# A change to a kernel

A Trainium2 kernel in raw Bass. Each change is traced through the code before it is run; then its result is given, and at the end why.

## The inputs

From the reference program:

~~~python
kernel_name = 'mk_xattn_ffn_d4_seqx_r8_f6e894'
~~~

The reference program's inputs, by name, type and shape:

~~~text
x: float32 [128, 64, 128]
ctx_1024: float32 [128, 64, 128]
mask_SxS2_bk1: bool [64, 64]
L0_xattn_Wq: float32 [128, 128]
L0_xattn_Wk: float32 [128, 128]
L0_xattn_Wv: float32 [128, 128]
L0_xattn_gru_wih: float32 [384, 128]
L0_xattn_gru_whh: float32 [384, 128]
L0_xattn_gru_bih: float32 [384]
L0_xattn_gru_bhh: float32 [384]
L0_xattn_slot_norm_w: float32 [128]
L0_xattn_input_norm_w: float32 [128]
L0_ffn_w_red: float32 [128, 16]
L0_ffn_wg: float32 [8, 16]
L0_ffn_w1: float32 [8, 128, 512]
L0_ffn_b1: float32 [8, 512]
L0_ffn_w2: float32 [8, 512, 128]
L0_ffn_b2: float32 [8, 128]
L1_xattn_Wq: float32 [128, 128]
L1_xattn_Wk: float32 [128, 128]
L1_xattn_Wv: float32 [128, 128]
L1_xattn_Wo: float32 [128, 128]
L1_xattn_q_norm_w: float32 [8]
L1_xattn_k_norm_w: float32 [8]
L1_ffn_gate_W: float32 [128, 4]
L1_ffn_gate_b: float32 [4]
L1_ffn_W1: float32 [4, 128, 128]
L1_ffn_b1: float32 [4, 128]
L1_ffn_g1: float32 [4, 128]
L1_ffn_be1: float32 [4, 128]
L1_ffn_W2: float32 [4, 128, 128]
L1_ffn_b2: float32 [4, 128]
L1_ffn_g2: float32 [4, 128]
L1_ffn_be2: float32 [4, 128]
L2_xattn_W_q: float32 [128, 128]
L2_xattn_b_q: float32 [128]
L2_xattn_W_k: float32 [128, 128]
L2_xattn_b_k: float32 [128]
L2_xattn_W_v: float32 [128, 128]
L2_xattn_b_v: float32 [128]
L2_xattn_W_o: float32 [128, 128]
L2_xattn_b_o: float32 [128]
L2_ffn_router_W: float32 [128, 8]
L2_ffn_router_b: float32 [8]
L2_ffn_W1: float32 [8, 128, 512]
L2_ffn_b1: float32 [8, 512]
L2_ffn_W2: float32 [8, 512, 128]
L2_ffn_b2: float32 [8, 128]
L3_xattn_Wq: float32 [128, 128]
L3_xattn_bq: float32 [128]
L3_xattn_Wk: float32 [128, 128]
L3_xattn_bk: float32 [128]
L3_xattn_Wv: float32 [128, 128]
L3_xattn_bv: float32 [128]
L3_ffn_gate_w: float32 [8, 128]
L3_ffn_gate_b: float32 [8]
L3_ffn_w1: float32 [8, 512, 128]
L3_ffn_b1: float32 [8, 512]
L3_ffn_w2: float32 [8, 128, 512]
L3_ffn_b2: float32 [8, 128]
~~~

## The kernel

This version passes the check below. Parts that the changes do not touch are left out, as marked.

~~~python
from contextlib import ExitStack
import numpy as np
import concourse.bass as bass
from concourse import mybir
F32 = mybir.dt.float32
I32 = mybir.dt.int32
U8 = mybir.dt.uint8
ALU = mybir.AluOpType
ACT = mybir.ActivationFunctionType
AX = mybir.AxisListType
D = 128
TOKENS = 8192
NT = 4
GROUP = NT * D
GROUPS = TOKENS // GROUP
S = 64
LN_EPS = 1e-5
RMS_EPS = 1e-6
def rows(dram, start, tiles=NT):
    return dram[bass.ds(start, tiles * D), :].rearrange("(t p) f -> p t f", p=D)
def at_start(i):
    return isinstance(i, int) and i == 0
def turns(eng, count, turn, last_apart=False):
    turn(0)
    with eng.Fori(1, count - 1 if last_apart else count) as i:
        turn(i)
    if last_apart:
        turn(count - 1, last=True)
class Space:
    def __init__(self, nc, ctx, phase):
        self.nc, self.ctx, self.phase, self.sems = nc, ctx, phase, []
# ... lines 32 to 35 left out
    def sb(self, name, shape, dt=F32):
        return self.ctx.enter_context(self.nc.sbuf_tensor(f"{self.phase}_{name}", shape, dt))
    def psum(self, name, shape):
        return self.ctx.enter_context(self.nc.psum_tensor(f"{self.phase}_{name}", shape, F32))
    def sem(self, name):
        self.sems.append(self.nc.alloc_semaphore(f"{self.phase}_{name}"))
        return self.sems[-1]
def slot_attention(nc, c, x_in, ctx_in, x_out):
    U = 2
    ROUNDS = 3
    SCALE = float(D) ** -0.5
    with ExitStack() as ctx:
# ... lines 48 to 52 left out
        ident, ones, pair_ones = m.sb("ident", [D, D]), m.sb("ones", [D, D]), m.sb("pair_ones", [D, D])
# ... lines 54 to 58 left out
        x_raw, c_raw = m.sb("x_raw", [D, U, NT, D]), m.sb("c_raw", [D, U, NT, D])
        stats, mv, mean = m.sb("stats", [D, U, 2 * NT, 6]), m.sb("mv", [D, U, 3, 2 * NT]), m.sb("mean", [D, U, 2 * NT])
        halves, quarters, per_row, eps = (m.sb(n, [D, 2 * NT]) for n in ("halves", "quarters", "per_row", "eps"))
        power, rstd = m.sb("power", [D, U, 2 * NT]), m.sb("rstd", [D, U, 2 * NT])
        xn, cn = m.sb("xn", [D, U, NT, D]), m.sb("cn", [D, U, NT, D])
# ... lines 64 to 73 left out
        x_res, x_new = m.sb("x_res", [D, U, NT, D]), m.sb("x_new", [D, U, NT, D])
        bank = m.psum("bank", [D, U, 4, GROUP])
        weights_in = m.sem("weights_in")
        pool_consts, dve_consts = m.sem("pool_consts"), m.sem("dve_consts")
# ... lines 78 to 88 left out
        block = ctx.enter_context(nc.Block())
        LOADS = 13
# ... lines 91 to 116 left out
        def _(pool):
# ... lines 118 to 122 left out
            def turn(i):
# ... lines 124 to 155 left out
        def _(act):
# ... lines 157 to 161 left out
            def turn(i):
# ... lines 163 to 204 left out
        def _(dve):
# ... lines 206 to 211 left out
            def turn(i):
# ... lines 213 to 226 left out
                for r in range(ROUNDS):
                    count = lambda u: (i * ROUNDS + r) * U + u + 1
# ... lines 229 to 235 left out
                    for u in range(U):
                        dve.wait_ge(s["scores_mm"], count(u))
                        dve.wait_ge(s["r_row_done"], count(u))
                        for b in range(2):
                            p = slice(S * b, S * b + S)
                            own = bank[p, u, 1].rearrange("p (t b q) -> p t b q", t=NT, b=2)[:, :, b]
# ... lines 242 to 286 left out
        def _(pe):
# ... lines 288 to 292 left out
            def turn(i):
# ... lines 294 to 314 left out
                for r in range(ROUNDS):
                    count = lambda u: (i * ROUNDS + r) * U + u + 1
# ... lines 317 to 349 left out
            turns(pe, GROUPS // U, turn)
E = 8
R_TILES = 16
R_STEPS = TOKENS // (R_TILES * D)
# ... lines 354 to 360 stand in the diff
    last.then_inc(s["stats_done"], 1)
    dve.wait_ge(s["stats_done"], k)
    nc.vector.tensor_tensor(parts[:, 0], stats[:, :, 1], stats[:, :, 4], ALU.add)
    nc.vector.tensor_tensor(parts[:, 1], stats[:, :, 1], stats[:, :, 4], ALU.subtract)
    nc.vector.tensor_tensor(parts[:, 2], stats[:, :, 2], stats[:, :, 5], ALU.add).then_inc(s["parts_done"], 1)
    dve.wait_ge(s["parts_done"], k)
    nc.vector.tensor_scalar(mean, parts[:, 0], 0.5, None, ALU.mult)
    nc.vector.tensor_tensor(parts[:, 1], parts[:, 1], parts[:, 1], ALU.mult)
# ... lines 369 to 375 stand in the diff
        ident, ones, before = m.sb("ident", [D, D]), m.sb("ones", [D, D]), m.sb("before", [D, D])
# ... lines 377 to 384 stand in the diff
        top, pick, prob, esum, posf, basef = (m.sb(n, [D, N]) for n in ("top", "pick", "prob", "esum", "posf", "basef"))
        tot, incl, base = (m.sb(n, [D, R_STEPS, E, T]) for n in ("tot", "incl", "base"))
        carry = m.sb("carry", [D, R_STEPS + 1, E])
# ... lines 388 to 409 stand in the diff
            for i in range(2):
# ... lines 411 to 439 stand in the diff
            if gate == "cosine":
                nc.gpsimd.memset(half8[:], 0.5).then_inc(pool_consts, 1)
# ... lines 442 to 458 stand in the diff
            if gate == "cosine":
                act.wait_ge(weights_in, 16 * LOADS)
                nc.scalar.activation(wsq[:], wg[:], ACT.Square, accum_out=wnorm[:]).then_inc(gates, 1)
            for i in range(R_STEPS):
                for g in range(T // 4):
                    act.wait_ge(s["turned"], i * (T // 4) + g + 1)
                    nc.scalar.activation(xnT[:, i % 2, g * 4 * D:(g + 1) * 4 * D], pT[:, g], ACT.Copy).then_inc(s["xnT_done"], 1)
                if weighted:
                    own = slice(i * T, (i + 1) * T)
                    act.wait_ge(s["shifted"], i + 1)
                    nc.scalar.activation(expo[:, own], expo[:, own], ACT.Exp).then_inc(s["exp_done"], 1)
        @block.vector
        def _(dve):
            dve.wait_ge(weights_in, 16 * LOADS)
            if gate == "cosine":
                dve.wait_ge(gates, 2)
                nc.vector.tensor_scalar(wnorm[:], wnorm[:], 1e-4, None, ALU.max).then_inc(gates, 1)
                dve.wait_ge(gates, 3)
                nc.vector.reciprocal(wnorm[:], wnorm[:]).then_inc(gates, 1)
                dve.wait_ge(gates, 4)
                nc.vector.tensor_scalar(wg[:], wg[:], wnorm[:], None, ALU.mult).then_inc(gates, 1)
                dve.wait_ge(gates, 6)
# ... lines 481 to 488 stand in the diff
                moments(nc, dve, raw[:, i % 2], T, stats[:, i % 2], parts[:, i % 2], mean[:, own], power[:, own], s, i + 1)
# ... lines 490 to 496 stand in the diff
                per_tile = lambda a: a.unsqueeze(2).broadcast_to([D, T, E])
                per_expert = lambda a: a.unsqueeze(1).broadcast_to([D, T, E])
                k = i + 1
                dve.wait_ge(s["logits_mm"], k)
                nc.vector.tensor_tensor(logit[:, own], pL[:, :T * E].rearrange("p (t e) -> p t e", t=T), per_expert(gb[:]), ALU.add).then_inc(s["logit_done"], 1)
                dve.wait_ge(s["logit_done"], k)
                nc.vector.tensor_reduce(top[:, own], logit[:, own], AX.X, ALU.max).then_inc(s["top_done"], 1)
# ... lines 504 to 510 left out
                nc.vector.tensor_reduce(pick[:, own], eq[:, own], AX.X, ALU.max).then_inc(s["pick_done"], 1)
                dve.wait_ge(s["pick_done"], k)
                nc.vector.tensor_tensor(hot[:, own], eq[:, own], per_tile(pick[:, own]), ALU.is_equal).then_inc(s["hot_done"], 1)
                dve.wait_ge(s["ranks_mm"], k)
                nc.vector.tensor_copy(tot[:, i], pS[:, :T * E].rearrange("p (t e) -> p e t", t=T)).then_inc(s["tot_done"], 1)
                dve.wait_ge(s["tot_done"], k)
                flat = lambda a: a.rearrange("p e t -> p (e t)")
# ... lines 518 to 530 stand in the diff
                    dve.wait_ge(s["esum_done"], k)
                    nc.vector.reciprocal(prob[:, own], esum[:, own]).then_inc(s["prob_done"], 1)
            for i in range(R_STEPS + 1):
                if i < R_STEPS:
# ... lines 535 to 537 left out
            NS = TOKENS // SLOT
            steps_done = [0]
            def step(ins):
# ... lines 541 to 560 stand in the diff
            if gate == "cosine":
                pe.wait_ge(gates, 5)
                nc.tensor.transpose(pW[:16, :E], wg[:], ident[:E, :E]).then_inc(gates, 1)
                pe.wait_ge(gates, 7)
                nc.tensor.matmul(pW[:, 16:16 + E], w_redT[:], wgT[:], start=True, stop=True).then_inc(gates, 1)
                pe.wait_ge(gate_done, 1)
            def logits(i):
                pe.wait_ge(s["norm_done"], i + 1)
                for g in range(T // 4):
# ... lines 570 to 576 stand in the diff
                for g in range(T // 4):
                    pe.wait_ge(s["xnT_done"], i * (T // 4) + g + 1)
                    for t in range(4 * g, 4 * g + 4):
                        last = nc.tensor.matmul(pL[:, t * E:(t + 1) * E], xnT[:, i % 2, t * D:(t + 1) * D], gw[:], start=True, stop=True)
                last.then_inc(s["logits_mm"], 1)
            def ranks(i):
# ... lines 583 to 587 left out
                nc.tensor.matmul(pS[:, :T * E], ones[:], hot_all, start=True, stop=True).then_inc(s["ranks_mm"], 1)
# ... lines 589 to 591 left out
def experts(nc, c, ph, xe, table_in, w, ye, gelu):
    RING = 4
    U = 2
    F = 4
# ... lines 596 to 605 stand in the diff
        x_loaded, w1_in, w2_in, saved = ([m.sem(f"{n}{r}") for r in range(RING)] for n in ("x_loaded", "w1_in", "w2_in", "saved"))
        s = {k: m.sem(k) for k in "turned xT_done hidden_mm act_done y_mm y_done".split()}
        block = ctx.enter_context(nc.Block())
        @block.sync
        def _(sp):
            sp.dma_start(tab[:], table_in).then_inc(tab_in, 16)
            sp.dma_start(ident[:], c["ident"]).then_inc(setup_in, 16)
            sp.wait_ge(tab_in, 16)
            def turn(i):
# ... lines 615 to 623 stand in the diff
                    sp.dma_start(b2[:, r], w[3][bass.ds(e, 1), :].broadcast_to([D, D])).then_inc(w2_in[r], 16)
            turns(sp, TURNS, turn)
        @block.gpsimd
        def _(pool):
            def turn(i):
# ... lines 629 to 638 stand in the diff
                act.wait_ge(s["turned"], k + 1)
                nc.scalar.activation(xT[:, u], pX[:, u, :SLOT], ACT.Copy).then_inc(s["xT_done"], 1)
            def turn(i, last=False):
                for r in range(RING):
                    k, u = i * RING + r, r % 2
                    act.wait_ge(w1_in[r], 32 * (i + 1))
                    for f in range(F):
                        act.wait_ge(s["hidden_mm"], k * F + (f | 1) + 1)
                        if f == 0 and not (last and r == RING - 1):
                            copy_turned(k + 1, 1 - u)
                        if gelu:
                            nc.scalar.activation(h[:, u, f], pH[:, u, f], ACT.Gelu, bias=b1[:, r, f:f + 1]).then_inc(s["act_done"], 1)
                        else:
                            nc.scalar.activation(h[:, u, f], pH[:, u, f], ACT.Relu, bias=b1[:, r, f:f + 1]).then_inc(s["act_done"], 1)
            copy_turned(0, 0)
            turns(act, TURNS, turn, True)
        @block.vector
        def _(dve):
# ... lines 657 to 665 stand in the diff
        @block.tensor
        def _(pe):
            pe.wait_ge(setup_in, 16)
            def turn_rows(i, r):
                k = i * RING + r
                pe.wait_ge(x_loaded[r], 16 * (i + 1))
# ... lines 672 to 678 stand in the diff
                pe.wait_ge(w1_in[r], 32 * (i + 1))
                pe.wait_ge(s["xT_done"], k + 1)
                for f in range(F):
                    if not (at_start(i) and r < 2):
                        pe.wait_ge(s["act_done"], (k - 2) * F + (f | 1) + 1)
                    nc.tensor.matmul(pH[:, u, f], w1[:, r, f * D:(f + 1) * D], xT[:, u], start=True, stop=True).then_inc(s["hidden_mm"], 1)
# ... lines 685 to 695 left out
            def turn(i, last=False):
                for r in range(RING):
                    if r < RING - 1:
                        turn_rows(i, r + 1)
                    elif not last:
                        turn_rows(i + 1, 0)
                    hidden(i, r)
                    if r:
                        second(i, r - 1)
                    elif not at_start(i):
                        second(i - 1, RING - 1)
# ... lines 707 to 710 left out
HD = D // H
B = GROUP // S
def attention(nc, c, ph, layer, x_in, ctx_in, w, x_out, combined):
    own_keys = layer == 3
    NS = 2 if own_keys else 1
    LEAD = 3 if layer == 2 else 2
    AHEAD = 1 if own_keys else 2
    RING = 2 * AHEAD
# ... lines 719 to 724 left out
    with ExitStack() as ctx:
        m = Space(nc, ctx, ph)
        ident, n_mask = m.sb("ident", [D, D]), m.sb("n_mask", [D, 8])
        wq, wk, wv = (m.sb(n, [D, D]) for n in ("wq", "wk", "wv"))
        minus_half = m.sb("minus_half", [D, NT])
        x_res, c_raw, xn = m.sb("x_res", [D, 2, NT, D]), m.sb("c_raw", [D, NT, D]), m.sb("xn", [D, NT, D])
        stats, parts = m.sb("stats", [D, NT, 6]), m.sb("parts", [D, 3, NT])
        mean, power, rstd = (m.sb(n, [D, NT]) for n in ("mean", "power", "rstd"))
        xT, cT = m.sb("xT", [D, GROUP]), m.sb("cT", [D, GROUP])
# ... lines 734 to 741 left out
        attn, x_new = m.sb("attn", [D, 2, NT, D]), m.sb("x_new", [D, NT, D])
        front = m.psum("front", [D, 2, GROUP])
        sc = m.psum("sc", [D, AHEAD, NS, 8 * S])
        turn = m.psum("turn", [D, NS, GROUP])
        pv = m.psum("pv", [D, 2, 512])
        loads = [(ident[:], c["ident"]), (n_mask[:], c["n_mask"]), (wq[:], w["q"]), (wk[:], w["k"]), (wv[:], w["v"])]
# ... lines 748 to 757 left out
        if rope:
            tab, wrow = m.sb("tab", [D, 4, HD]), m.sb("wrow", [D, 4, HD])
            qk, qs = m.sb("qk", [D, 2, NT * H, HD]), m.sb("qs", [D, 2, NT * H, HD])
            ssq, rr = m.sb("ssq", [D, 2, NT * H]), m.sb("rr", [D, 2, NT * H])
            loads += [(tab[:], c["rope"])]
            for k, v in enumerate(w["norm"]):
# ... lines 764 to 773 stand in the diff
        c_loaded, saved = m.sem("c_loaded"), m.sem("saved")
        s = {k: m.sem(k) for k in (
            "stats_done parts_done mean_done power_done rstd_done norm_done turned_x turned_c xT_done cT_done twice_done "
# ... lines 777 to 779 left out
        block = ctx.enter_context(nc.Block())
        LAST = GROUPS - 1
# ... lines 782 to 784 left out
        def schedule(eng, slot):
# ... lines 786 to 792 left out
            for p in range(2):
                for b in range(B):
                    slot(LAST - 1 + p, p, b, p == 0)
        @block.sync
        def _(sp):
            for dst, src in loads:
# ... lines 799 to 804 stand in the diff
            def store(j):
                sp.wait_ge(s["new_done"], j + 1)
                sp.dma_start(rows(x_out, j * GROUP), x_new[:]).then_inc(saved, 16)
            load(0, 0)
            def slot(j, p, b, more):
                if b == 0 and more and combined:
                    sp.wait_ge(y_used, j + 1)
                    load(j + 1, 1 - p)
                if b == 1 and project and not at_start(j):
                    store(j - 1)
                if b == 1 and more and not combined:
                    load(j + 1, 1 - p)
                if b == B - 1 and not project:
                    store(j)
            schedule(sp, slot)
            if project:
                store(LAST)
            sp.wait_ge(saved, 16 * GROUPS)
        @block.gpsimd
        def _(pool):
            nc.gpsimd.memset(minus_half[:], -0.5).then_inc(pool_consts, 1)
            nc.gpsimd.memset(qg[:], 0.0).then_inc(pool_consts, 1)
            nc.gpsimd.memset(vx[:], 0.0).then_inc(pool_consts, 1)
            pool.wait_ge(pool_consts, 3)
            for a in range(2):
# ... lines 830 to 846 stand in the diff
            def cosines(j):
                if rope:
                    pool.wait_ge(s["swapped"], j + 1)
# ... lines 850 to 852 left out
            def mask(j, p, b):
# ... lines 854 to 857 left out
                for src in range(NS):
                    last = nc.gpsimd.tensor_tensor(kn[:, b % 2, src], kT[:, p, src, b * S:(b + 1) * S].unsqueeze(1).broadcast_to([D, 8, S]),
                                                   n_mask[:].unsqueeze(2).broadcast_to([D, 8, S]), ALU.mult)
                last.then_inc(s["masked"], 1)
            def negate(j, p, b):
# ... lines 863 to 871 stand in the diff
                pool.wait_ge(dve_ready, 1)
            for b in range(LEAD):
                mask(0, 0, b + 1)
                negate(0, 0, b)
            def slot(j, p, b, more):
                if more or b + LEAD + 1 < B:
                    mask(*at(j, p, b + LEAD + 1))
                if more and b == TURN - 1:
                    rstd_of(j + 1)
                if more or b + LEAD < B:
# ... lines 882 to 889 stand in the diff
            act.wait_ge(weights_in, LOADS)
            act.wait_ge(dve_consts, 1)
            def turned(j):
                act.wait_ge(s["turned_x"], j + 1)
                nc.scalar.activation(xT[:], front[:, 0], ACT.Copy).then_inc(s["xT_done"], 1)
# ... lines 895 to 924 left out
            def roots(j):
                act.wait_ge(s["ssqeps_done"], j + 1)
                nc.scalar.activation(rr[:], ssq[:], ACT.Sqrt).then_inc(s["sqrt_done"], 1)
# ... lines 928 to 969 left out
        def _(dve):
# ... lines 971 to 981 left out
            dve.wait_ge(dve_consts, 1)
            dve.wait_ge(pool_consts, 5)
# ... lines 984 to 990 stand in the diff
                        last = nc.vector.scalar_tensor_tensor(x_res[:, p, t], y[:, t], prob[:, bass.ds(j * NT + t, 1)], x_raw[:, t], ALU.mult, ALU.add)
                    last.then_inc(y_used, 1)
                    dve.wait_ge(y_used, j + 1)
# ... lines 994 to 1132 left out
        def _(pe):
# ... lines 1134 to 1254 left out
def layernorm_experts(nc, c, ph, x_in, w, x_out):
    U = 2
    with ExitStack() as ctx:
        m = Space(nc, ctx, ph)
        ident, ones = m.sb("ident", [D, D]), m.sb("ones", [D, D])
# ... lines 1260 to 1265 left out
        x, xn, xT = m.sb("x", [D, U, NT, D]), m.sb("xn", [D, U, NT, D]), m.sb("xT", [D, U, GROUP])
        stats, parts = m.sb("stats", [D, U, NT, 6]), m.sb("parts", [D, U, 3, NT])
        mean, power, rstd = (m.sb(n, [D, U, NT]) for n in ("mean", "power", "rstd"))
# ... lines 1269 to 1274 left out
        mixed, x_new, x_sum = (m.sb(n, [D, U, NT, D]) for n in ("mixed", "x_new", "x_sum"))
        ln_eps = m.sb("ln_eps", [D, 1])
        bank = m.psum("bank", [D, U, 4, GROUP])
        loads = [(ident[:], c["ident"]), (ones[:], c["ones"]), (gw[:], w["gate_W"]), (gb[:], w["gate_b"].broadcast_to([D, E4])),
# ... lines 1279 to 1282 left out
        LOADS = 16 * len(loads)
        weights_in, pool_consts, mean_steps, b1_mm = (m.sem(n) for n in ("weights_in", "pool_consts", "mean_steps", "b1_mm"))
        x_loaded = [m.sem(f"x_loaded{u}") for u in range(U)]
        saved = [m.sem(f"saved{u}") for u in range(U)]
# ... lines 1287 to 1292 left out
        block = ctx.enter_context(nc.Block())
# ... lines 1294 to 1297 left out
        def _(sp):
            for u in range(U):
                sp.dma_start(x[:, u], rows(x_in, u * GROUP)).then_inc(x_loaded[u], 16)
            for dst, src in loads:
                sp.dma_start(dst, src).then_inc(weights_in, 16)
            def body(i, last=False):
                for u in range(U):
                    if not last:
                        sp.wait_ge(s["mixed_done"], (i * U + u) * NT + NT)
                        sp.dma_start(x[:, u], rows(x_in, (i + 1) * U * GROUP + u * GROUP)).then_inc(x_loaded[u], 16)
                for u in range(U):
                    sp.wait_ge(s["new_done"], i * U + u + 1)
                    sp.dma_start(rows(x_out, i * U * GROUP + u * GROUP), x_new[:, u]).then_inc(saved[u], 16)
            turns(sp, STEPS, body, True)
            for u in range(U):
                sp.wait_ge(saved[u], 16 * STEPS)
        @block.gpsimd
        def _(pool):
            nc.gpsimd.memset(minus_half[:], -0.5).then_inc(pool_consts, 1)
            nc.gpsimd.memset(euler[:], float(np.e)).then_inc(pool_consts, 1)
            pool.wait_ge(pool_consts, 2)
            pool.wait_ge(weights_in, LOADS)
            def turn(i):
                for u in range(U):
                    k = i * U + u + 1
                    pool.wait_ge(s["power_done"], k)
                    nc.gpsimd.tensor_tensor(rstd[:, u], power[:, u], minus_half[:], ALU.pow).then_inc(s["rstd_done"], 1)
                for u in range(U):
                    k = i * U + u + 1
                    pool.wait_ge(s["diff_done"], k)
                    nc.gpsimd.tensor_tensor(ratio[:, u], euler[:], ratio[:, u], ALU.pow).then_inc(s["ratio_done"], 1)
                for u in range(U):
                    for t in range(NT):
                        k = (i * U + u) * NT + t + 1
                        if t == 0:
                            pool.wait_ge(s["factor_done"], i * U + u + 1)
                        nc.gpsimd.tensor_tensor(y[:, u, t], y[:, u, t], ssq[:, u, t].unsqueeze(2).broadcast_to([D, E4, D]), ALU.mult).then_inc(s["weighed"], 1)
                        pool.wait_ge(s["weighed"], k)
                        nc.gpsimd.tensor_tensor(y[:, u, t], y[:, u, t], g2[:], ALU.mult).then_inc(s["gained"], 1)
            turns(pool, STEPS, turn)
        @block.scalar
        def _(act):
            act.wait_ge(mean_steps, 4)
            def turn(i):
# ... lines 1342 to 1371 left out
        def _(dve):
# ... lines 1373 to 1387 left out
            def turn(i):
# ... lines 1389 to 1469 left out
        def _(pe):
# ... lines 1471 to 1473 left out
            def turn(i):
# ... lines 1475 to 1507 left out
                for u in range(U):
# ... lines 1509 to 1513 left out
                    last.then_inc(s["share_turned"], 1)
                    pe.wait_ge(s["shareT_done"], k)
                    for t in range(NT):
# ... lines 1517 to 1585 stand in the diff
        freqs = np.float32(theta) ** (-np.arange(0, HD, 2, dtype=np.float32) / HD)
        angle = np.arange(S, dtype=np.float32)[:, None] * freqs[None, :]
        cos, sin = np.cos(angle), np.sin(angle)
# ... lines 1589 to 1591 left out
def constants():
    ar = np.arange
    return {
        "ident": np.eye(D, dtype=np.float32),
        "ones": np.ones((D, D), np.float32),
        "pair_ones": np.kron(np.eye(2, dtype=np.float32), np.ones((S, S), np.float32)),
        "pair_ident": np.tile(np.eye(S, dtype=np.float32), (2, 1)),
# ... lines 1599 to 1604 stand in the diff
        "zero_row": np.zeros((1, E), np.float32),
    }
def layout(a):
# ... lines 1608 to 1650 left out
~~~

## The check

Each version is built for the chip and then run in the instruction-level simulator with its race detector on. The run must end, and the outputs must be finite and agree with the reference within bounds. A version can fail by a data race, a semaphore race, a deadlock, NaN or inf, wrong values, a read of memory that it has not written, or a refusal by the build. The simulator fills memory that was never written with NaN and refuses most reads of bytes that still belong to an earlier tile.

## Change 1, to the kernel above

~~~diff
--- before.py
+++ after.py
@@ -354,7 +354,12 @@
 SLOT_TILES = 2
 SLOT = SLOT_TILES * D
 SLOTS = TOKENS // SLOT + E
-XE_ROWS = SLOTS * SLOT
+TABLE_STEPS = 13
+EXPERT_ROWS = TOKENS + SLOT
+IDLE = E * EXPERT_ROWS
+XE_ROWS = IDLE + SLOT
+XE_COLS = D + 1
+YE_ROWS = TOKENS + SLOT
 def moments(nc, dve, raw, tiles, stats, parts, mean, power, s, k):
     for t in range(tiles):
         last = nc.vector.bn_stats(stats[:, t], raw[:, t])
@@ -369,7 +374,7 @@
     nc.vector.tensor_scalar(parts[:, 2], parts[:, 2], 1.0 / D, LN_EPS, ALU.mult, ALU.add).then_inc(s["mean_done"], 1)
     dve.wait_ge(s["mean_done"], k)
     nc.vector.scalar_tensor_tensor(power, parts[:, 1], 0.25, parts[:, 2], ALU.mult, ALU.add).then_inc(s["power_done"], 1)
-def route(nc, c, ph, x_in, gate, xe, pos_out, prob_out, table_out, weighted, clear):
+def route(nc, c, ph, x_in, gate, xe, prob_out, table_out, weighted):
     with ExitStack() as ctx:
         m = Space(nc, ctx, ph)
         T, N = R_TILES, TOKENS // D
@@ -377,8 +382,9 @@
         gw, gb = m.sb("gw", [D, E]), m.sb("gb", [D, E])
         minus_half = m.sb("minus_half", [D, T])
         falling, restart = m.sb("falling", [D, E]), m.sb("restart", [D, E, T])
-        zeros = m.sb("zeros", [D, NT, D])
-        raw, xn, xnT = m.sb("raw", [D, 2, T, D]), m.sb("xn", [D, N, D]), m.sb("xnT", [D, 2, T * D])
+        idle = m.sb("idle", [D, SLOT_TILES, XE_COLS])
+        token_no = m.sb("token_no", [D, N + SLOT_TILES], I32)
+        raw, xn, xnT = m.sb("raw", [D, 2, T, D]), m.sb("xn", [D, N, XE_COLS]), m.sb("xnT", [D, 2, T * D])
         stats, parts = m.sb("stats", [D, 2, T, 6]), m.sb("parts", [D, 2, 3, T])
         mean, power, rstd = (m.sb(n, [D, N]) for n in ("mean", "power", "rstd"))
         logit, hot, eq, expo, rank = (m.sb(n, [D, N, E]) for n in ("logit", "hot", "eq", "expo", "rank"))
@@ -388,22 +394,22 @@
         pos = m.sb("pos", [D, N], I32)
         steps, slot_no = m.sb("steps", [D, TOKENS // SLOT]), m.sb("slot_no", [D, SLOTS])
         over, need = m.sb("over", [D, E, TOKENS // SLOT]), m.sb("need", [D, E])
-        cum, first = m.sb("cum", [D, E]), m.sb("first", [D, E])
-        past, tabf, tab = m.sb("past", [D, SLOTS, E]), m.sb("tabf", [D, SLOTS]), m.sb("tab", [D, SLOTS], I32)
+        cum, jump, count, end = m.sb("cum", [D, E]), m.sb("jump", [D, E]), m.sb("count", [D, E]), m.sb("end", [D, E], I32)
+        past, tabf, tab = m.sb("past", [D, 2, SLOTS, E]), m.sb("tabf", [D, 2, SLOTS]), m.sb("tab", [D, 2, SLOTS], I32)
         pT = m.psum("pT", [D, 4, 4 * D])
         pL, pR, pS, pW = (m.psum(n, [D, 512]) for n in ("pL", "pR", "pS", "pW"))
         weights_in, pool_consts, gate_done = m.sem("weights_in"), m.sem("pool_consts"), m.sem("gate_done")
-        gates, cleared, scattered, saved = m.sem("gate_steps"), m.sem("cleared"), m.sem("scattered"), m.sem("saved")
+        gates, scattered, saved = m.sem("gate_steps"), m.sem("scattered"), m.sem("saved")
         raw_in = [m.sem(f"raw_in{u}") for u in range(2)]
         s = {k: m.sem(k) for k in (
             "stats_done parts_done mean_done power_done rstd_done norm_done turned xnT_done logits_mm logit_done top_done "
             "eq_done eqw_done pick_done hot_done shifted exp_done esum_done prob_done ranks_mm tot_done incl_done base0_done "
-            "base_done rank_done carry_done table_step pos_done").split()}
-        LOADS = 8
+            "base_done rank_done own_rank_done posf_done numbered carry_done table_step pos_done").split()}
+        LOADS = 10
         if gate == "cosine":
             w_redT, wg, wgT = m.sb("w_redT", [16, D]), m.sb("wg", [E, 16]), m.sb("wgT", [16, E])
             wsq, wnorm, half8 = m.sb("wsq", [E, 16]), m.sb("wnorm", [E, 1]), m.sb("half8", [E, 1])
-            LOADS = 9
+            LOADS = 11
         block = ctx.enter_context(nc.Block())
         @block.sync
         def _(sp):
@@ -411,29 +417,28 @@
                 sp.dma_start(raw[:, i], rows(x_in, i * T * D, T)).then_inc(raw_in[i], 16)
             own = ((w_redT, c["L0_w_redT"]), (wg, c["L0_wg"])) if gate == "cosine" else ((gw, gate[0]),)
             for dst, src in own + ((ident, c["ident"]), (ones, c["ones"]), (before, c["before"]), (falling, c["falling"]),
-                                   (steps, c["steps"]), (slot_no, c["slot_no"])):
-                sp.dma_start(dst[:], src).then_inc(weights_in, 16)
+                                   (steps, c["steps"]), (slot_no, c["slot_no"]), (token_no, c["token_no"]), (carry[:, 0], c["expert_row"])):
+                sp.dma_start(dst if dst.__class__ is bass.AP else dst[:], src).then_inc(weights_in, 16)
             bias = c["zero_row"][0:1, :E] if gate == "cosine" else gate[1]
             sp.dma_start(gb[:], bias.broadcast_to([D, E])).then_inc(weights_in, 16)
             for i in range(2, R_STEPS):
                 sp.wait_ge(s["norm_done"], i - 1)
                 sp.dma_start(raw[:, i % 2], rows(x_in, i * T * D, T)).then_inc(raw_in[i % 2], 16)
-            if clear:
-                sp.wait_ge(pool_consts, 3)
-                for r in range(0, XE_ROWS, GROUP):
-                    sp.dma_start(rows(xe, r), zeros[:]).then_inc(cleared, 16)
-            sp.wait_ge(s["table_step"], 9)
-            sp.dma_start(table_out, tab[0:1]).then_inc(saved, 16)
-            sp.wait_ge(s["pos_done"], 1)
-            sp.dma_start(pos_out, pos[:]).then_inc(saved, 16)
             if weighted:
                 sp.wait_ge(s["prob_done"], R_STEPS)
                 sp.dma_start(prob_out, prob[:]).then_inc(saved, 16)
-            sp.wait_ge(saved, 48 if weighted else 32)
+            sp.wait_ge(s["table_step"], TABLE_STEPS)
+            sp.dma_start(table_out, tab[0:1].rearrange("p a n -> p (a n)")).then_inc(saved, 16)
+            sp.wait_ge(s["numbered"], 2)
+            for e in range(E):
+                behind = sp.value_load(end[0:1, e:e + 1], min_val=0, max_val=XE_ROWS - SLOT)
+                sp.dma_start(rows(xe, behind, SLOT_TILES), idle[:]).then_inc(saved, 16)
+            sp.dma_start(rows(xe, IDLE, SLOT_TILES), idle[:]).then_inc(saved, 16)
+            sp.wait_ge(saved, 16 * (E + (3 if weighted else 2)))
         @block.gpsimd
         def _(pool):
             nc.gpsimd.memset(minus_half[:], -0.5).then_inc(pool_consts, 1)
-            nc.gpsimd.memset(zeros[:], 0.0).then_inc(pool_consts, 1)
+            nc.gpsimd.memset(idle[:], 0.0).then_inc(pool_consts, 1)
             nc.gpsimd.memset(restart[:], 1.0).then_inc(pool_consts, 1)
             pool.wait_ge(pool_consts, 3)
             nc.gpsimd.memset(restart[:, :, 0:1], 0.0).then_inc(pool_consts, 1)
@@ -442,17 +447,22 @@
                 pool.wait_ge(pool_consts, 5)
                 pool.wait_ge(gates, 1)
                 nc.gpsimd.tensor_tensor(wnorm[:], wnorm[:], half8[:], ALU.pow).then_inc(gates, 1)
-            for i in range(R_STEPS):
+            def roots(i):
                 own = slice(i * T, (i + 1) * T)
                 pool.wait_ge(s["power_done"], i + 1)
                 nc.gpsimd.tensor_tensor(rstd[:, own], power[:, own], minus_half[:], ALU.pow).then_inc(s["rstd_done"], 1)
-            pool.wait_ge(s["norm_done"], R_STEPS)
-            pool.wait_ge(s["pos_done"], 1)
-            if clear:
-                pool.wait_ge(cleared, 16 * (XE_ROWS // GROUP))
-            for t in range(N):
-                pool.indirect_dma_start(out=xe, out_offset=bass.IndirectOffsetOnAxis(ap=pos[:, t:t + 1], axis=0),
-                                        in_=xn[:, t], in_offset=None).then_inc(scattered, 16)
+            def scatter(i):
+                pool.wait_ge(s["pos_done"], i + 1)
+                pool.wait_ge(s["norm_done"], i + 1)
+                pool.wait_ge(s["numbered"], 1)
+                for t in range(i * T, (i + 1) * T):
+                    pool.indirect_dma_start(out=xe, out_offset=bass.IndirectOffsetOnAxis(ap=pos[:, t:t + 1], axis=0),
+                                            in_=xn[:, t], in_offset=None).then_inc(scattered, 16)
+            for i in range(R_STEPS + 2):
+                if i < R_STEPS:
+                    roots(i)
+                if i > 1:
+                    scatter(i - 2)
             pool.wait_ge(scattered, 16 * N)
         @block.scalar
         def _(act):
@@ -481,8 +491,9 @@
                 nc.vector.tensor_copy(wgT[:], pW[:16, :E]).then_inc(gates, 1)
                 dve.wait_ge(gates, 8)
                 nc.vector.tensor_copy(gw[:], pW[:, 16:16 + E]).then_inc(gate_done, 1)
-            nc.vector.memset(carry[:, 0], 0.0).then_inc(s["carry_done"], 1)
             dve.wait_ge(pool_consts, 4)
+            nc.vector.tensor_copy(xn[:, :, D].bitcast(I32), token_no[:, :N]).then_inc(s["numbered"], 1)
+            nc.vector.tensor_copy(idle[:, :, D].bitcast(I32), token_no[:, N:]).then_inc(s["numbered"], 1)
             def normalise(i):
                 own = slice(i * T, (i + 1) * T)
                 dve.wait_ge(raw_in[i % 2], 16 * (i // 2 + 1))
@@ -490,7 +501,7 @@
                 dve.wait_ge(s["rstd_done"], i + 1)
                 for t in range(T):
                     a = i * T + t
-                    last = nc.vector.tensor_scalar(xn[:, a], raw[:, i % 2, t], mean[:, a:a + 1], rstd[:, a:a + 1], ALU.subtract, ALU.mult)
+                    last = nc.vector.tensor_scalar(xn[:, a, :D], raw[:, i % 2, t], mean[:, a:a + 1], rstd[:, a:a + 1], ALU.subtract, ALU.mult)
                 last.then_inc(s["norm_done"], 1)
             def choose(i):
                 own = slice(i * T, (i + 1) * T)
@@ -518,13 +529,20 @@
                 nc.vector.tensor_tensor_scan(flat(incl[:, i]), flat(restart[:]), flat(tot[:, i]), 0.0, ALU.mult, ALU.add).then_inc(s["incl_done"], 1)
                 dve.wait_ge(s["incl_done"], k)
                 nc.vector.tensor_tensor(base[:, i], incl[:, i], tot[:, i], ALU.subtract).then_inc(s["base0_done"], 1)
-                dve.wait_ge(s["carry_done"], k)
+                if i:
+                    dve.wait_ge(s["carry_done"], i)
                 nc.vector.tensor_tensor(carry[:, i + 1], carry[:, i], incl[:, i, :, T - 1], ALU.add).then_inc(s["carry_done"], 1)
                 dve.wait_ge(s["base0_done"], k)
                 nc.vector.tensor_tensor(base[:, i], base[:, i], carry[:, i].unsqueeze(2).broadcast_to([D, E, T]), ALU.add).then_inc(s["base_done"], 1)
                 dve.wait_ge(s["base_done"], k)
                 nc.vector.tensor_tensor(rank[:, own], pR[:, :T * E].rearrange("p (t e) -> p t e", t=T),
                                         base[:, i].rearrange("p e t -> p t e"), ALU.add).then_inc(s["rank_done"], 1)
+                dve.wait_ge(s["rank_done"], k)
+                nc.vector.tensor_tensor(rank[:, own], rank[:, own], hot[:, own], ALU.mult).then_inc(s["own_rank_done"], 1)
+                dve.wait_ge(s["own_rank_done"], k)
+                nc.vector.tensor_reduce(posf[:, own], rank[:, own], AX.X, ALU.add).then_inc(s["posf_done"], 1)
+                dve.wait_ge(s["posf_done"], k)
+                nc.vector.tensor_copy(pos[:, own], posf[:, own]).then_inc(s["pos_done"], 1)
                 if weighted:
                     dve.wait_ge(s["exp_done"], k)
                     nc.vector.tensor_reduce(esum[:, own], expo[:, own], AX.X, ALU.add).then_inc(s["esum_done"], 1)
@@ -541,20 +559,21 @@
                 steps_done[0] += 1
                 ins.then_inc(s["table_step"], 1)
                 dve.wait_ge(s["table_step"], steps_done[0])
-            dve.wait_ge(s["carry_done"], R_STEPS + 1)
-            step(nc.vector.tensor_tensor(over[:], carry[:, R_STEPS].unsqueeze(2).broadcast_to([D, E, NS]), steps[:].unsqueeze(1).broadcast_to([D, E, NS]), ALU.is_gt))
+            per_slot = lambda a: a[:].unsqueeze(1).broadcast_to([D, SLOTS, E])
+            dve.wait_ge(s["carry_done"], R_STEPS)
+            step(nc.vector.tensor_copy(end[:], carry[:, R_STEPS]))
+            step(nc.vector.tensor_tensor(count[:], carry[:, R_STEPS], carry[:, 0], ALU.subtract))
+            step(nc.vector.tensor_tensor(over[:], count[:].unsqueeze(2).broadcast_to([D, E, NS]), steps[:].unsqueeze(1).broadcast_to([D, E, NS]), ALU.is_gt))
             step(nc.vector.tensor_reduce(need[:], over[:], AX.X, ALU.add))
             step(nc.vector.tensor_tensor_scan(cum[:], ones[:, :E], need[:], 0.0, ALU.mult, ALU.add))
-            step(nc.vector.tensor_tensor(past[:], slot_no[:].unsqueeze(2).broadcast_to([D, SLOTS, E]), cum[:].unsqueeze(1).broadcast_to([D, SLOTS, E]), ALU.is_ge))
-            step(nc.vector.tensor_tensor(first[:], cum[:], need[:], ALU.subtract))
-            step(nc.vector.tensor_scalar(first[:], first[:], float(SLOT), None, ALU.mult))
+            step(nc.vector.tensor_scalar(jump[:], need[:], -float(SLOT), float(EXPERT_ROWS), ALU.mult, ALU.add))
+            step(nc.vector.tensor_tensor(past[:, 0], slot_no[:].unsqueeze(2).broadcast_to([D, SLOTS, E]), per_slot(cum), ALU.is_ge))
+            step(nc.vector.tensor_tensor(past[:, 1], past[:, 0], per_slot(jump), ALU.mult))
             step(nc.vector.tensor_reduce(tabf[:], past[:], AX.X, ALU.add))
-            step(nc.vector.tensor_scalar(tabf[:], tabf[:], float(E - 1), None, ALU.min))
+            step(nc.vector.tensor_scalar(tabf[:, 0], tabf[:, 0], float(E - 1), None, ALU.min))
+            step(nc.vector.scalar_tensor_tensor(tabf[:, 1], slot_no[:], float(SLOT), tabf[:, 1], ALU.mult, ALU.add))
+            step(nc.vector.tensor_scalar(tabf[:, 1], tabf[:, 1], float(IDLE), None, ALU.min))
             step(nc.vector.tensor_copy(tab[:], tabf[:]))
-            step(nc.vector.tensor_tensor(rank[:], rank[:], first[:].unsqueeze(1).broadcast_to([D, N, E]), ALU.add))
-            step(nc.vector.tensor_tensor(rank[:], rank[:], hot[:], ALU.mult))
-            step(nc.vector.tensor_reduce(posf[:], rank[:], AX.X, ALU.add))
-            nc.vector.tensor_copy(pos[:], posf[:]).then_inc(s["pos_done"], 1)
         @block.tensor
         def _(pe):
             pe.wait_ge(weights_in, 16 * LOADS)
@@ -570,7 +589,7 @@
                     if i:
                         pe.wait_ge(s["xnT_done"], (i - 1) * (T // 4) + g + 1)
                     for t in range(4):
-                        last = nc.tensor.transpose(pT[:, g, t * D:(t + 1) * D], xn[:, i * T + g * 4 + t], ident[:])
+                        last = nc.tensor.transpose(pT[:, g, t * D:(t + 1) * D], xn[:, i * T + g * 4 + t, :D], ident[:])
                     last.then_inc(s["turned"], 1)
                 if i:
                     pe.wait_ge(s["logit_done"], i)
@@ -596,10 +615,11 @@
     TURNS = SLOTS // RING
     with ExitStack() as ctx:
         m = Space(nc, ctx, ph)
-        ident, tab = m.sb("ident", [D, D]), m.sb("tab", [1, SLOTS], I32)
+        ident, tab = m.sb("ident", [D, D]), m.sb("tab", [1, 2 * SLOTS], I32)
         w1, w2 = m.sb("w1", [D, RING, F * D]), m.sb("w2", [D, RING, F * D])
         b1, b2 = m.sb("b1", [D, RING, F]), m.sb("b2", [D, RING, D])
-        x, xT = m.sb("x", [D, RING, SLOT_TILES, D]), m.sb("xT", [D, U, SLOT])
+        x, xT = m.sb("x", [D, RING, SLOT_TILES, XE_COLS]), m.sb("xT", [D, U, SLOT])
+        token = m.sb("token", [D, RING, SLOT_TILES], I32)
         h, y = m.sb("h", [D, U, F, SLOT]), m.sb("y", [D, RING, SLOT_TILES, D])
         pX, pH, pY = m.psum("pX", [D, U, 512]), m.psum("pH", [D, U, F, SLOT]), m.psum("pY", [D, U, 512])
         setup_in, tab_in, store_turn = m.sem("setup_in"), m.sem("tab_in"), m.sem("store_turn")
@@ -615,9 +635,10 @@
                 for r in range(RING):
                     k = i * RING + r
                     e = sp.value_load(tab[0:1, bass.ds(k, 1)], min_val=0, max_val=E - 1)
+                    first_row = sp.value_load(tab[0:1, bass.ds(k + SLOTS, 1)], min_val=0, max_val=IDLE)
                     if not at_start(i):
                         sp.wait_ge(s["y_done"], k - RING + 1)
-                    sp.dma_start(x[:, r], rows(xe, k * SLOT, SLOT_TILES)).then_inc(x_loaded[r], 16)
+                    sp.dma_start(x[:, r], rows(xe, first_row, SLOT_TILES)).then_inc(x_loaded[r], 16)
                     sp.dma_start(w1[:, r], w[0][bass.ds(e * D, D), :]).then_inc(w1_in[r], 16)
                     sp.dma_start(b1[:, r], w[1][bass.ds(e * D, D), :]).then_inc(w1_in[r], 16)
                     sp.dma_start(w2[:, r], w[2][bass.ds(e * D, D), :]).then_inc(w2_in[r], 16)
@@ -629,10 +650,12 @@
                 for r in range(RING):
                     pool.wait_ge(s["y_done"], i * RING + r + 1)
                     pool.sem_inc(store_turn, 1)
-                    pool.dma_start(rows(ye, (i * RING + r) * SLOT, SLOT_TILES), y[:, r]).then_inc(saved[r], 16)
+                    for t in range(SLOT_TILES):
+                        pool.indirect_dma_start(out=ye, out_offset=bass.IndirectOffsetOnAxis(ap=token[:, r, t:t + 1], axis=0),
+                                                in_=y[:, r, t], in_offset=None).then_inc(saved[r], 16)
             turns(pool, TURNS, turn)
             for r in range(RING):
-                pool.wait_ge(saved[r], 16 * TURNS)
+                pool.wait_ge(saved[r], 16 * SLOT_TILES * TURNS)
         @block.scalar
         def _(act):
             def copy_turned(k, u):
@@ -657,9 +680,12 @@
             def turn(i):
                 for r in range(RING):
                     k = i * RING + r
+                    dve.wait_ge(x_loaded[r], 16 * (i + 1))
+                    dve.wait_ge(w2_in[r], 32 * (i + 1))
                     dve.wait_ge(s["y_mm"], k + 1)
                     if not at_start(i):
-                        dve.wait_ge(saved[r], 16 * i)
+                        dve.wait_ge(saved[r], 16 * SLOT_TILES * i)
+                    nc.vector.tensor_copy(token[:, r], x[:, r, :, D].bitcast(I32))
                     nc.vector.tensor_tensor(y[:, r], pY[:, r % 2, :SLOT].rearrange("p (t f) -> p t f", t=SLOT_TILES),
                                             b2[:, r].unsqueeze(1).broadcast_to([D, SLOT_TILES, D]), ALU.add).then_inc(s["y_done"], 1)
             turns(dve, TURNS, turn)
@@ -672,7 +698,7 @@
                 if not (at_start(i) and r < 2):
                     pe.wait_ge(s["xT_done"], k - 1)
                 for t in range(SLOT_TILES):
-                    last = nc.tensor.transpose(pX[:, r % 2, t * D:(t + 1) * D], x[:, r, t], ident[:])
+                    last = nc.tensor.transpose(pX[:, r % 2, t * D:(t + 1) * D], x[:, r, t, :D], ident[:])
                 last.then_inc(s["turned"], 1)
             def hidden(i, r):
                 k, u = i * RING + r, r % 2
@@ -764,10 +790,10 @@
                 loads += [(wrow[:, 2 * k], v.broadcast_to([D, HD]))]
                 loads += [(wrow[:, 2 * k + 1, a:a + HD // 2], v[:, HD // 2 - a:HD - a].broadcast_to([D, HD // 2])) for a in (0, HD // 2)]
         if combined:
-            pos, prob = m.sb("pos", [D, TOKENS // D], I32), m.sb("prob", [D, TOKENS // D])
-            pos_now, y, x_raw = m.sb("pos_now", [D, NT], I32), m.sb("y", [D, NT, D]), m.sb("x_raw", [D, NT, D])
-            loads += [(pos[:], combined[1]), (prob[:], combined[2])]
-            pos_step, pos_turn, y_in, y_used = m.sem("pos_step"), m.sem("pos_turn"), m.sem("y_in"), m.sem("y_used")
+            prob = m.sb("prob", [D, TOKENS // D])
+            y, x_raw = m.sb("y", [D, NT, D]), m.sb("x_raw", [D, NT, D])
+            loads += [(prob[:], combined[1])]
+            y_in, y_used = m.sem("y_in"), m.sem("y_used")
         LOADS = 16 * len(loads)
         weights_in, pool_consts, dve_consts, dve_ready = (m.sem(n) for n in ("weights_in", "pool_consts", "dve_consts", "dve_ready"))
         x_loaded = [m.sem(f"x_loaded{p}") for p in range(2)]
@@ -799,6 +825,8 @@
                 sp.dma_start(dst, src).then_inc(weights_in, 16)
             def load(j, p):
                 sp.dma_start(x_raw[:] if combined else x_res[:, p], rows(x_in, j * GROUP)).then_inc(x_loaded[p], 16)
+                if combined:
+                    sp.dma_start(y[:], rows(combined[0], j * GROUP)).then_inc(y_in, 16)
                 if not at_start(j):
                     sp.wait_ge(s["turned_c"], j)
                 sp.dma_start(c_raw[:], rows(ctx_in, j * GROUP)).then_inc(c_loaded, 16)
@@ -830,17 +858,6 @@
                 nc.gpsimd.memset(vx[a * S:a * S + S, :, :, :, :, a, HD:].rearrange("p x s b n o -> p (x s b n) o"), 1.0).then_inc(pool_consts, 1)
             pool.wait_ge(weights_in, LOADS)
             pool.wait_ge(pool_consts, 5)
-            def gather(j):
-                if not combined:
-                    return
-                nc.gpsimd.tensor_copy(pos_now[:], pos[:, bass.ds(j * NT, NT)]).then_inc(pos_step, 1)
-                pool.wait_ge(pos_step, j + 1)
-                if not at_start(j):
-                    pool.wait_ge(y_used, j)
-                pool.sem_inc(pos_turn, 1)
-                for t in range(NT):
-                    pool.indirect_dma_start(out=y[:, t], out_offset=None, in_=combined[0],
-                                            in_offset=bass.IndirectOffsetOnAxis(ap=pos_now[:, t:t + 1], axis=0)).then_inc(y_in, 16)
             def rstd_of(j):
                 pool.wait_ge(s["power_done"], j + 1)
                 nc.gpsimd.tensor_tensor(rstd[:], power[:], minus_half[:], ALU.pow).then_inc(s["rstd_done"], 1)
@@ -863,9 +880,7 @@
                 if layer == 2:
                     pool.wait_ge(s["kept"], j * B + b + 1)
                     nc.gpsimd.tensor_tensor(e[:, b % RING, 0], e[:, b % RING, 0], neg[:].unsqueeze(1).broadcast_to([D, 8, S]), ALU.add).then_inc(s["negated"], 1)
-            gather(0)
             rstd_of(0)
-            gather(1)
             cosines(0)
             mask(0, 0, 0)
             if layer == 2:
@@ -882,8 +897,6 @@
                     negate(*at(j, p, b + LEAD))
                 if more and b == 4:
                     cosines(j + 1)
-                if more and b == 3 and not (isinstance(j, int) and j + 2 > LAST):
-                    gather(j + 2)
             schedule(pool, slot)
         @block.scalar
         def _(act):
@@ -984,7 +997,7 @@
             def mean_variance(j, p):
                 dve.wait_ge(x_loaded[p], 16 * ((j - p) // 2 + 1) if isinstance(j, int) else 8 * (j - p) + 16)
                 if combined:
-                    dve.wait_ge(y_in, 16 * NT * (j + 1))
+                    dve.wait_ge(y_in, 16 * (j + 1))
                     if not isinstance(j, int) or j > 1:
                         dve.wait_ge(s["new_done"], j - 1)
                     for t in range(NT):
@@ -1517,69 +1530,62 @@
                         last = nc.tensor.matmul(bank[:, u, 1, t * D:(t + 1) * D], shareT[:, u, t * D:(t + 1) * D], be2[:], start=True, stop=True)
                     last.then_inc(s["offset_mm"], 1)
             turns(pe, STEPS, turn)
-def combine(nc, ph, x_in, ye, pos_in, x_out):
+def combine(nc, ph, x_in, ye, x_out):
     RING = 4
     with ExitStack() as ctx:
         m = Space(nc, ctx, ph)
-        pos = m.sb("pos", [D, TOKENS // D], I32)
-        x, y, x_new = (m.sb(n, [D, RING, NT, D]) for n in ("x", "y", "x_new"))
-        pos_loaded, added = m.sem("pos_loaded"), m.sem("added")
-        x_loaded, gathered, saved = ([m.sem(f"{n}{r}") for r in range(RING)] for n in ("x_loaded", "gathered", "saved"))
+        x, y = (m.sb(n, [D, RING, NT, D]) for n in ("x", "y"))
+        added = m.sem("added")
+        loaded, saved = ([m.sem(f"{n}{r}") for r in range(RING)] for n in ("loaded", "saved"))
         block = ctx.enter_context(nc.Block())
+        TURNS = GROUPS // RING
         @block.sync
         def _(sp):
-            sp.dma_start(pos[:], pos_in).then_inc(pos_loaded, 16)
-            for g in range(GROUPS):
-                if g >= RING:
-                    sp.wait_ge(added, g - RING + 1)
-                sp.dma_start(x[:, g % RING], rows(x_in, g * GROUP)).then_inc(x_loaded[g % RING], 16)
-        @block.gpsimd
-        def _(pool):
-            pool.wait_ge(pos_loaded, 16)
-            for g in range(GROUPS):
-                if g >= RING:
-                    pool.wait_ge(added, g - RING + 1)
-                for t in range(NT):
-                    pool.indirect_dma_start(out=y[:, g % RING, t], out_offset=None, in_=ye,
-                                            in_offset=bass.IndirectOffsetOnAxis(ap=pos[:, g * NT + t:g * NT + t + 1], axis=0)).then_inc(gathered[g % RING], 16)
+            def turn(i):
+                for r in range(RING):
+                    if not at_start(i):
+                        sp.wait_ge(saved[r], 16 * i)
+                    sp.dma_start(x[:, r], rows(x_in, (i * RING + r) * GROUP)).then_inc(loaded[r], 16)
+                    sp.dma_start(y[:, r], rows(ye, (i * RING + r) * GROUP)).then_inc(loaded[r], 16)
+            turns(sp, TURNS, turn)
         @block.vector
         def _(dve):
-            for g in range(GROUPS):
-                r, turn = g % RING, g // RING + 1
-                dve.wait_ge(x_loaded[r], 16 * turn)
-                dve.wait_ge(gathered[r], 16 * NT * turn)
-                if turn > 1:
-                    dve.wait_ge(saved[r], 16 * (turn - 1))
-                nc.vector.tensor_tensor(x_new[:, r], y[:, r], x[:, r], ALU.add).then_inc(added, 1)
+            def turn(i):
+                for r in range(RING):
+                    dve.wait_ge(loaded[r], 32 * (i + 1))
+                    nc.vector.tensor_tensor(x[:, r], y[:, r], x[:, r], ALU.add).then_inc(added, 1)
+            turns(dve, TURNS, turn)
         @block.scalar
         def _(act):
-            for g in range(GROUPS):
-                act.wait_ge(added, g + 1)
-                act.dma_start(rows(x_out, g * GROUP), x_new[:, g % RING]).then_inc(saved[g % RING], 16)
+            def turn(i):
+                for r in range(RING):
+                    act.wait_ge(added, i * RING + r + 1)
+                    act.dma_start(rows(x_out, (i * RING + r) * GROUP), x[:, r]).then_inc(saved[r], 16)
+            turns(act, TURNS, turn)
             for r in range(RING):
-                act.wait_ge(saved[r], 16 * (GROUPS // RING))
+                act.wait_ge(saved[r], 16 * TURNS)
 def build(nc, t, x, out):
     def scratch(name, shape, dt=F32):
         return nc.dram_tensor(name, shape, dt).ap()
     x1, x2, x3, x4, x5, x6 = (scratch(f"x_{n}", (TOKENS, D)) for n in range(1, 7))
-    xe, ye = scratch("expert_in", (XE_ROWS, D)), scratch("expert_out", (XE_ROWS, D))
-    pos, prob, table = scratch("pos", (D, TOKENS // D), I32), scratch("prob", (D, TOKENS // D)), scratch("table", (1, SLOTS), I32)
+    xe, ye = scratch("expert_in", (XE_ROWS, XE_COLS)), scratch("expert_out", (YE_ROWS, D))
+    prob, table = scratch("prob", (D, TOKENS // D)), scratch("table", (1, 2 * SLOTS), I32)
     part = lambda prefix: {k[len(prefix):]: v for k, v in t.items() if k.startswith(prefix)}
     expert = lambda prefix: [t[prefix + k] for k in ("w1", "b1", "w2", "b2")]
     slot_attention(nc, t, x, t["ctx"], x1)
-    route(nc, t, "route0", x1, "cosine", xe, pos, prob, table, True, True)
+    route(nc, t, "route0", x1, "cosine", xe, prob, table, True)
     experts(nc, t, "experts0", xe, table, expert("L0f_"), ye, True)
     w = part("L1a_")
     w["norm"] = (w["qn"], w["kn"])
-    attention(nc, t, "att1", 1, x1, t["ctx"], w, x2, (ye, pos, prob))
+    attention(nc, t, "att1", 1, x1, t["ctx"], w, x2, (ye, prob))
     layernorm_experts(nc, t, "lnx1", x2, part("L1f_"), x3)
     attention(nc, t, "att2", 2, x3, t["ctx"], part("L2a_"), x4, None)
-    route(nc, t, "route2", x4, (t["L2f_gw"], t["L2f_gb"]), xe, pos, prob, table, True, False)
+    route(nc, t, "route2", x4, (t["L2f_gw"], t["L2f_gb"]), xe, prob, table, True)
     experts(nc, t, "experts2", xe, table, expert("L2f_"), ye, False)
-    attention(nc, t, "att3", 3, x4, t["ctx"], part("L3a_"), x5, (ye, pos, prob))
-    route(nc, t, "route3", x5, (t["L3f_gw"], t["L3f_gb"]), xe, pos, prob, table, False, False)
+    attention(nc, t, "att3", 3, x4, t["ctx"], part("L3a_"), x5, (ye, prob))
+    route(nc, t, "route3", x5, (t["L3f_gw"], t["L3f_gb"]), xe, prob, table, False)
     experts(nc, t, "experts3", xe, table, expert("L3f_"), ye, False)
-    combine(nc, "combine3", x5, ye, pos, out)
+    combine(nc, "combine3", x5, ye, out)
 def rope_tables():
     out = np.zeros((D, 4, HD), np.float32)
     for k, (theta, scale) in enumerate(((32.0, HD ** -0.5), (1000.0, 1.0))):
@@ -1599,6 +1605,8 @@
         "before": np.triu(np.ones((D, D), np.float32), 1),
         "falling": np.tile(ar(E, 0, -1, dtype=np.float32), (D, 1)),
         "steps": np.tile(ar(TOKENS // SLOT, dtype=np.float32) * SLOT, (D, 1)),
+        "token_no": (np.arange(TOKENS // D + SLOT_TILES)[None] * D + np.arange(D)[:, None]).astype(np.int32),
+        "expert_row": np.tile(ar(E, dtype=np.float32) * EXPERT_ROWS, (D, 1)),
         "slot_no": np.tile(ar(SLOTS, dtype=np.float32), (D, 1)),
         "n_mask": (((ar(D) // HD) % 8)[:, None] == ar(8)[None]).astype(np.float32),
         "rope": rope_tables(),
~~~

### Trace

**Step 1. The hunks in order.**
- Constants: `EXPERT_ROWS = 8192 + 256 = 8448`, `IDLE = 67584`, `XE_ROWS = 67840`, `XE_COLS = 129`, `YE_ROWS = 8448`. `SLOTS` stays 40.
- `route` buffers: `idle`, `token_no`, `end`, `jump`, `count` are new. `xn` is 129 wide, and `past`, `tabf`, `tab` are doubled. `zeros`, `first` and `cleared` go. New semaphores: `numbered`, `own_rank_done`, `posf_done`.
- `route` sync: two more loads, no clear, nine idle stores to `xe`, new `saved` total.
- `route` pool: scatters are interleaved with `roots`.
- `route` vector: token column, `carry[:, 0]` from DMA, `pos` per step, 13 table steps.
- `experts`: `first_row`, a `token` buffer, and indirect stores to `ye`.
- `attention`: the gather becomes a plain load on sync.
- `combine`: looped, in place, no gather.
- `build` and constants: shapes and arguments.

**Step 2. Load counts in `route`.** Without cosine: `gw`, ident, ones, before, falling, steps, slot_no, token_no, `carry[:, 0]` and `gb` make 10. Cosine has two own loads, so 11. Both match `LOADS`. Vector waits `weights_in` at 16*LOADS before it reads `token_no` or `carry[:, 0]`.

**Step 3. Who writes column D of `xn` and `idle`?** `idle` is zeroed by pool, and vector waits `pool_consts` 4 before writing its column. `numbered` 1 covers `xn`, 2 covers `idle`. Both increments come from one FIFO engine. Scatter waits 1, sync waits 2. The int32 copies hold at most 8447, below 2^24, so they are exact. The normalise step writes only `:D`.

**Step 4. Carry and position.** At i=0 the wait is skipped and `carry[:, 0]` comes from the load. At i=1 the wait is 1, at i=3 it is 3, and the total is 4, as `dve.wait_ge(s["carry_done"], R_STEPS)` asks. `rank` waits `rank_done` k, is masked by `hot` under `own_rank_done`, reduced under `posf_done`, then copied to `pos`. The base includes e*8448, so a token of expert 2 with rank 5 gets 16901. Every value is below 2^24.

**Step 5. Can pool deadlock?** The order is roots 0, roots 1, roots 2, scatter 0, roots 3, scatter 1, scatter 2, scatter 3. Scatter 0 needs `pos_done` 1. The vector loop makes `R_STEPS + 1` trips, with lines 535 to 537 left out. A lag of one trip puts step 0's positions before normalise 2, which needs roots 2 and not roots 3. Scatter 1 similarly has roots 3 issued before it. No cycle is visible.

**Step 6. Table arithmetic.** Steps: end, count, over, need, cum, jump, past0, past1, reduce, min, fused, min, copy. That is 13, equal to `TABLE_STEPS`. For need = [4,5,...], slot 5: cum0=4 is passed, so the row is 5*256 + 8448 - 1024 = 8704 = 8448 + 256, the second block of expert 1. A slot past the last cum gives at least 67584 and is clamped to `IDLE`. `tab[0:1]` flattened is 80 wide, as `table` is.

**Step 7. Are all rows of a slot written?** A partial slot ends at most 255 rows after `end[e]`. Sync writes 256 idle rows from `end[e]`. The region holds 8192+256 rows, so it cannot enter the next expert. Scatter targets stop at end-1, so sync stores and pool scatters touch disjoint bytes although nothing orders them. `saved` totals: E + 1 idle + table + prob = E+3, or E+2. These agree.

**Step 8. `experts`, vector side.** `x_loaded[r]` at 16*(i+1) precedes the token copy. Sync refills x only after `y_done`, incremented by the add behind the copy on the same FIFO queue. `token[:, r]` is rewritten after `saved[r]` reaches 32*i, which is two DMAs of 16 per turn. At i=1 that is 32, the full set. The final wait is 16*2*10 = 320. Register use on sync grows by one `value_load` per slot. The register allocator is not shown, so a refusal there cannot be established.

**Step 9. Indirect stores to `ye`: can two name the same row?** Real tokens appear once each. Idle rows carry `token_no[:, N:]`, which is 8192 + t*128 + p. Take expert 0 with 1000 tokens. Slot 3 covers ranks 768 to 1023, and its last 24 rows are idle rows 0 to 23, bearing tokens 8192 to 8215. Expert 1 with 1010 tokens ends with 14 idle rows, bearing tokens 8192 to 8205. Idle slots at the end all read block `IDLE` and all bear 8192 to 8447.

**Step 10. What orders those stores?** Pool does `pool.wait_ge(s["y_done"], i * RING + r + 1)`, then `pool.sem_inc(store_turn, 1)`, then two indirect DMAs. No wait on any `saved` stands between slot k and slot k+1. Vector's `dve.wait_ge(saved[r], 16 * SLOT_TILES * i)` orders only slot k-4 before slot k, through the same r. For two neighbouring idle slots, say 38 and 39, `saved[2]` and `saved[3]` are awaited only after both have been issued. With 8192 tokens over eight experts, the needed slots sum to at most 39, so slot 39 is always idle. If needs total 36 or so, slots 36 to 39 are all idle. If they total 39, slot 38 is a partial one of some expert, which also has idle rows unless its count is a multiple of 256. Either way rows 8192 onward get two writes in flight together.

**Step 11. Does the queue order them?** The Trainium skill's DMA page says two DMAs through the same engine and queue are not ordered in their writes, and nothing orders DMAs across the 16 engines; the completion semaphore is the ordering available. So this is an unordered write against a write in DRAM. The values are never read, since `rows(ye, j * GROUP)` stops at row 8191, so no wrong number follows. The old kernel stored each slot to its own rows, so this overlap is new.

**Step 12. `attention`.** Sync waits `y_used` j+1 before load(j+1), which fills `x_raw` and `y`. Vector reads both before that increment. `y_in` now rises 16 per group and the wait is 16*(j+1). `combined[1]` is `prob`. The waits on `pos_step` and `pos_turn` went with their block.

**Step 13. `combine`.** Turn i waits `saved[r]` 16*i before refilling x and y. Loads give 32 per turn, and the wait is 32*(i+1). The store waits `added` i*4+r+1. The final total is 16*TURNS. It closes.

**Step 14. Weighing.** Table, counts and values are consistent. The one fault found is the shared spill rows of `ye`, met first in `experts0` where two partial or idle slots store with no completion wait between. It exists on any routing with two such neighbours. The doubt is whether the detector sees rows of an indirect DMA, and whether it treats one queue as ordered. The forecast is a data race, with a pass as the near alternative.

Verdict before the run: it fails with a data race (chance of passing: 45 in 100).

### Result

The version failed with a data race.

~~~text
RaceCondition: Single-core race (core 0)
WRITE(expert_out) without proper synchronization with prior op WRITE(expert_out) that updates experts0_saved2 to 176, but this WRITE only waited on experts0_saved2 >= 160 since its last clear or decrement (20 increments before that are not counted). Both are SDMA packets (numbered per (queue, engine) ring, over the whole run, in the order their producers registered them): prior is packet #108 on SWDGE queue 0 (qPoolDynamic) engine 0; current is packet #115 on SWDGE queue 0 (qPoolDynamic) engine 0: same ring (engine 0), but no packet from #108 up to (not including) #115 carries DMB or WB, and a [cut]
Prior Instruction I-3073 :  PL DMACopy out=[dt.float32@expert_out_set:[[128, 8448], [1, 128]]] in=[dt.float32@experts0_y_set+512:[[1024, 128], [1, 128]], dt.int32@experts0_token_set+4:[[8, 128], [1, 1]], R[Pool_last_index_3071]] queue=qPoolDynamic mode=Copy oob_is_err=True cce_op=AluOpType.bypass single_packet=False ant_dge_precooked=False  update:S[experts0_saved2]+=16
Current Instruction I-3066 :  PL DMACopy out=[dt.float32@expert_out_set:[[128, 8448], [1, 128]]] in=[dt.float32@experts0_y_set+384:[[1024, 128], [1, 128]], dt.int32@experts0_token_set+3:[[8, 128], [1, 1]], R[Pool_last_index_3064]] queue=qPoolDynamic mode=Copy oob_is_err=True cce_op=AluOpType.bypass single_packet=False ant_dge_precooked=False  update:S[experts0_saved1]+=16
~~~

## Trying a fix

Steps 9 to 11 found this. `experts0_y_set+512`, token +4, is slot 22's first tile, bringing `saved2` to 176; `+384`, token +3, is slot 25's second. Only `saved2` 160 was awaited. Distinct spill rows for every idle block cure it without waits. The message is cut.

~~~diff
--- before.py
+++ after.py
@@ -358,7 +358,8 @@
 EXPERT_ROWS = TOKENS + SLOT
 IDLE = E * EXPERT_ROWS
-XE_ROWS = IDLE + SLOT
+IDLE_TILES = 2 * E * SLOT_TILES
+XE_ROWS = IDLE + E * SLOT
 XE_COLS = D + 1
-YE_ROWS = TOKENS + SLOT
+YE_ROWS = TOKENS + IDLE_TILES * D
 def moments(nc, dve, raw, tiles, stats, parts, mean, power, s, k):
     for t in range(tiles):
@@ -383,6 +384,6 @@
         minus_half = m.sb("minus_half", [D, T])
         falling, restart = m.sb("falling", [D, E]), m.sb("restart", [D, E, T])
-        idle = m.sb("idle", [D, SLOT_TILES, XE_COLS])
-        token_no = m.sb("token_no", [D, N + SLOT_TILES], I32)
+        idle = m.sb("idle", [D, IDLE_TILES, XE_COLS])
+        token_no = m.sb("token_no", [D, N + IDLE_TILES], I32)
         raw, xn, xnT = m.sb("raw", [D, 2, T, D]), m.sb("xn", [D, N, XE_COLS]), m.sb("xnT", [D, 2, T * D])
         stats, parts = m.sb("stats", [D, 2, T, 6]), m.sb("parts", [D, 2, 3, T])
@@ -433,6 +434,6 @@
             for e in range(E):
                 behind = sp.value_load(end[0:1, e:e + 1], min_val=0, max_val=XE_ROWS - SLOT)
-                sp.dma_start(rows(xe, behind, SLOT_TILES), idle[:]).then_inc(saved, 16)
-            sp.dma_start(rows(xe, IDLE, SLOT_TILES), idle[:]).then_inc(saved, 16)
+                sp.dma_start(rows(xe, behind, SLOT_TILES), idle[:, e * SLOT_TILES:(e + 1) * SLOT_TILES]).then_inc(saved, 16)
+            sp.dma_start(rows(xe, IDLE, E * SLOT_TILES), idle[:, E * SLOT_TILES:]).then_inc(saved, 16)
             sp.wait_ge(saved, 16 * (E + (3 if weighted else 2)))
         @block.gpsimd
@@ -573,5 +574,5 @@
             step(nc.vector.tensor_scalar(tabf[:, 0], tabf[:, 0], float(E - 1), None, ALU.min))
             step(nc.vector.scalar_tensor_tensor(tabf[:, 1], slot_no[:], float(SLOT), tabf[:, 1], ALU.mult, ALU.add))
-            step(nc.vector.tensor_scalar(tabf[:, 1], tabf[:, 1], float(IDLE), None, ALU.min))
+            step(nc.vector.tensor_scalar(tabf[:, 1], tabf[:, 1], float(XE_ROWS - SLOT), None, ALU.min))
             step(nc.vector.tensor_copy(tab[:], tabf[:]))
         @block.tensor
@@ -636,5 +637,5 @@
                     k = i * RING + r
                     e = sp.value_load(tab[0:1, bass.ds(k, 1)], min_val=0, max_val=E - 1)
-                    first_row = sp.value_load(tab[0:1, bass.ds(k + SLOTS, 1)], min_val=0, max_val=IDLE)
+                    first_row = sp.value_load(tab[0:1, bass.ds(k + SLOTS, 1)], min_val=0, max_val=XE_ROWS - SLOT)
                     if not at_start(i):
                         sp.wait_ge(s["y_done"], k - RING + 1)
@@ -1606,5 +1607,5 @@
         "falling": np.tile(ar(E, 0, -1, dtype=np.float32), (D, 1)),
         "steps": np.tile(ar(TOKENS // SLOT, dtype=np.float32) * SLOT, (D, 1)),
-        "token_no": (np.arange(TOKENS // D + SLOT_TILES)[None] * D + np.arange(D)[:, None]).astype(np.int32),
+        "token_no": (np.arange(TOKENS // D + IDLE_TILES)[None] * D + np.arange(D)[:, None]).astype(np.int32),
         "expert_row": np.tile(ar(E, dtype=np.float32) * EXPERT_ROWS, (D, 1)),
         "slot_no": np.tile(ar(SLOTS, dtype=np.float32), (D, 1)),
~~~

Needed slots total 32 to 39, so at most eight are idle. The table's own arithmetic gives them `IDLE + 256 * (k - total)`, at most `XE_ROWS - SLOT`. Eight expert tails and eight idle blocks carry distinct numbers, 8192 to 12287. Counts stay the same. `idle` grows to 16512 bytes per partition, which likely fits. A later phase may still hide a fault. Chance of passing: 83 in 100.

The patched version passed the check.

The run confirms the cure under the detector; the patched version was not run on a chip. No row from 8192 up is now named twice in one `experts` call, and no wait was added, so stores of neighbouring slots may still be in flight together. The cost is a larger `idle`, `token_no`, `xe` and `ye`. The kept `ALU.min` no longer binds. A completion wait in Pool before each slot's stores would also have served, but would give up that overlap.

## Why change 1 failed

The rule is from the Trainium skill's DMA page: writes of two DMAs, even on one ring, are not ordered by the queue; a wait on the earlier one's completion semaphore before the later one is issued orders them. Before the change, each slot stored to its own rows of `ye`, so none was needed.

Only the checker objects: the readers of `ye` stop at row 8191, so either write order leaves the used rows intact.

The trace in hindsight. The forecast of a data race was right. Steps 9 to 11 decided it. The two runs settle step 14's doubt: the detector does not take one queue as ordering these two writes (the message), and it compares the rows of an indirect DMA, since the patched version issues the same stores with no added wait.

Step 12 is false in "The waits on `pos_step` and `pos_turn` went with their block": `pos_turn` was only incremented, and the waits removed were on `pos_step` and `y_used`. The reported slots are three apart: the stores of any two slots less than four apart have no completion wait between them. Step 5 rested partly on the left-out lines 535 to 537, and step 8 left the register allocator open; the patched version keeps that load and builds.

To carry over. When plain stores to separate rows become indirect stores by carried row numbers, check that padding rows also get numbers unique among all stores in flight, even if nobody reads those rows.
